# A change to a kernel

A Trainium2 kernel in raw Bass. Each change is traced through the code before it is run; then its result is given, and at the end why.

## The inputs

The reference program's inputs, by name, type and shape:

~~~text
L0_attn_x: float32 [4, 512, 128]
L0_attn_wq: float32 [128, 128]
L0_attn_wk: float32 [128, 128]
L0_attn_wv: float32 [128, 128]
L0_attn_wo: float32 [128, 128]
L0_ffn_wqkv: float32 [2, 128, 1536]
L0_ffn_q_scale: float32 [2, 64]
L0_ffn_k_scale: float32 [2, 64]
L0_ffn_wo: float32 [2, 512, 128]
L0_ffn_ln_g: float32 [2, 128]
L0_ffn_ln_b: float32 [2, 128]
L0_ffn_w1: float32 [2, 128, 682]
L0_ffn_b1: float32 [2, 682]
L0_ffn_w2: float32 [2, 341, 128]
L0_ffn_b2: float32 [2, 128]
L1_attn_w_qkv: float32 [128, 6144]
L1_attn_w_out: float32 [1024, 128]
L1_ffn_router_w: float32 [128, 8]
L1_ffn_router_b: float32 [8]
L1_ffn_W1: float32 [8, 128, 512]
L1_ffn_b1: float32 [8, 512]
L1_ffn_W2: float32 [8, 512, 128]
L1_ffn_b2: float32 [8, 128]
L2_attn_time_mix_k: float32 [1, 1, 128]
L2_attn_time_mix_v: float32 [1, 1, 128]
L2_attn_time_mix_r: float32 [1, 1, 128]
L2_attn_time_decay: float32 [128]
L2_attn_time_first: float32 [128]
L2_attn_Wk: float32 [128, 128]
L2_attn_Wv: float32 [128, 128]
L2_attn_Wr: float32 [128, 128]
L2_attn_Wo: float32 [128, 128]
L2_ffn_Wr: float32 [8, 128]
L2_ffn_Wqkv: float32 [8, 128, 384]
L2_ffn_Wo: float32 [8, 128, 128]
L3_attn_norm_w: float32 [128]
L3_attn_norm_b: float32 [128]
L3_attn_W_in: float32 [256, 128]
L3_attn_b_in: float32 [256]
L3_attn_A: float32 [256, 16]
L3_attn_B_ssm: float32 [256, 16]
L3_attn_C_ssm: float32 [256, 16]
L3_attn_W_out: float32 [128, 256]
L3_attn_b_out: float32 [128]
L3_ffn_gate_w: float32 [64, 128]
L3_ffn_w_gate: float32 [64, 96, 128]
L3_ffn_w_up: float32 [64, 96, 128]
L3_ffn_w_down: float32 [64, 128, 96]
~~~

## The kernel

This version passes the check below. Parts that the changes do not touch are left out, as marked.

~~~python
from contextlib import ExitStack
import concourse.bass as bass
from concourse import mybir
from concourse.alu_op_type import AluOpType as ALU
ACT = mybir.ActivationFunctionType
AX = mybir.AxisListType.X
F32 = mybir.dt.float32
BF16 = mybir.dt.bfloat16
U32 = mybir.dt.uint32
P = 128
B, S, D = 4, 512, 128
TB = S // P
# ... lines 13 to 1005 left out
        after = core.cf[:, C_AFTER:C_AFTER + P].unsqueeze(1).to_broadcast([P, TB, P])
# ... lines 1007 to 1150 left out
                        for u in range(NU):
                            project(b, h + 2, u + 1)
                            turn_probs(b, h, u)
                        look_scores(b, h + 2)
                        if h == 0:
                            pe.wait_ge(added, b + 1)
                        weigh_values(b, h)
                        if h == TURN_AT:
                            turn(pe, core, ln, b + 1, xn, psP, turned)
                    pe.wait_ge(y_ready, b + 1)
                    for t in range(TB):
                        last = pe.transpose(psO[:, t * P:(t + 1) * P], yT[:, t * P:(t + 1) * P], core.ident)
                    last.then_inc(y_turned, 1)
            @block.vector
            def _(dve):
                def mask_look(b, h):
                    dve.wait_ge(look_tanh, b * H + h + 1)
                    dve.scalar_tensor_tensor(out=look[:, :].rearrange("p (t i) -> p t i", t=TB),
                                             in0=th_look[:, :].rearrange("p (t i) -> p t i", t=TB), scalar=1.0,
                                             in1=after, op0=ALU.add, op1=ALU.mult).then_inc(look_ready, 1)
                def lowering(b, h):
                    dve.wait_ge(sum_tanh, b * H + h + 1)
                    dve.scalar_tensor_tensor(out=lower[:, h % 2, :], in0=th_sum[:, :], scalar=1.0, in1=psD[:, :],
                                             op0=ALU.add, op1=ALU.mult).then_inc(lower_ready, 1)
                ln.vector(dve, 0, lambda t: core.X[:, t, :], lambda t: xn[:, t, :])
                mask_look(0, 0)
                lowering(0, 0)
                mask_look(0, 1)
                dve.wait_ge(xt_ready, 1)
                dve.tensor_copy(xT[:, :], xT_next[:, :]).then_inc(xt_moved, 1)
                dve.memset(inv[:, :], 0.0).then_inc(added, 1)
                dve.wait_ge(added, 1)
                with dve.Fori(0, B) as b:
                    def next_tokens(t):
                        return core.X[:, b * TB + TB + t, :]
                    for h in range(H):
                        c = Chain(dve, vec, b * (H * VEC) + h * VEC)
                        if h == LN_AT:
                            ln.statistics(dve, b + 1, next_tokens)
                        if h == LN_AT + 1:
                            ln.finish(dve, b + 1, next_tokens, lambda t: xn[:, t, :])
                        lowering(b, h + 1)
                        dve.wait_ge(lower_ready, b * H + h + 1)
                        for u in range(NU + 1):
                            if u < NU:
                                dve.wait_ge(scores_done, (b * H + h) * NU + u + 1)
                                for i, at in UNITS[u]:
                                    diag = psS[:, u, at + i * P:at + (i + 1) * P]
                                    c(dve.scalar_tensor_tensor(out=diag, in0=lower[:, h % 2, i * P:(i + 1) * P],
                                                               scalar=-0.5, in1=diag, op0=ALU.mult, op1=ALU.add))
                                c.wait()
                                for i, at in UNITS[u]:
                                    last = dve.tensor_reduce(neg_max[:, i:i + 1], psS[:, u, at:at + (i + 1) * P],
                                                             AX, ALU.max, negate=True)
                                last.then_inc(max_ready, 1)
                            if u >= 1:
                                dve.wait_ge(probs_ready, (b * H + h) * NU + u)
                                for i, at in UNITS[u - 1]:
                                    c(dve.reciprocal(inv[:, i:i + 1], sums[:, i:i + 1]))
                                c.wait()
                                for i, at in UNITS[u - 1]:
                                    row = probs[:, u - 1, at:at + (i + 1) * P]
                                    last = dve.tensor_scalar(row, row, inv[:, i:i + 1], None, ALU.mult)
                                last.then_inc(normed, 1)
                        assert c.n == VEC, c.n
                        mask_look(b, h + 2)
                    dve.tensor_copy(xT[:, :], xT_next[:, :]).then_inc(xt_moved, 1)
                    dve.wait_ge(y_turned, b + 1)
                    add_to_stream(dve, core, b, psO[:, :], added)
                    dve.wait_ge(added, b + 2)
def layer0_ffn(nc, core):
    DEPTH, H, DH, WIN = 2, 8, 64, 64
    HALF = D // 2
    HID = 341
    CH = (HID + P - 1) // P
    last_rows = HID - (CH - 1) * P
    K = WIN + P
    QK_SCALE = 8.0
    NU = TB * 2
    HU = H // 2
# ... lines 1231 to 1237 stand in the diff
        def sem(name):
            return core.semaphore(ctx, "L0f_" + name)
        ln = LayerNorm(nc, ctx, "L0f_ln", core)
        w = core.w["L0f"]
        x = sb("x", [P, TB, D])
        h = sb("h", [P, TB, D])
        hT = sb("hT", [P, S])
        table = sb("table", [P, DEPTH, 2, 2, TB * DH])
        scratch = sb("scratch", [P, 2 * HU * K])
        squares = scratch[:, 0:2 * S].rearrange("p (j n) -> p j n", j=2)
        norms = sb("norms", [P, 2, TB, H])
        root = sb("root", [P, 2, TB, H])
        guess = sb("guess", [P, 2, TB, H])
        corr = sb("corr", [P, 2, TB, H])
        inv_norm = sb("inv_norm", [P, 2, TB, H])
        qk = sb("qk", [P, 2, TB, S])
        part = sb("part", [P, 2, S])
        qkT = sb("qkT", [P, 2, HU, S])
        v = sb("v", [P, TB, S])
        v_before = sb("v_before", [WIN, TB, S])
        neg_max = sb("neg_max", [P, TB, H])
        bias = sb("bias", [P, TB, H])
        sums = sb("sums", [P, TB, H])
        inv = sb("inv", [P, TB, H])
        probs = scratch[:, :].rearrange("p (j g k) -> p j g k", j=2, g=HU)
        own_T = qk[:, 1, 0:2, :]
        before_T = qk[0:WIN, 1, 2:4, :]
        o = part[:, 0, :]
        oT = part[:, 1, :]
        gelu = qk[:, 0, 0:CH, :]
        gated = qk[:, 1, 0:CH, :]
        psS = ctx.enter_context(nc.psum_tensor("L0f_psS", [P, 4, S], F32))
        psP = ctx.enter_context(nc.psum_tensor("L0f_psP", [P, 2, S], F32))
        psO = ctx.enter_context(nc.psum_tensor("L0f_psO", [P, S], F32))
        psX = ctx.enter_context(nc.psum_tensor("L0f_psX", [P, S], F32))
        (tables, shifted, half_ready, h_ready, turned, ht_ready, qk_done, squared, vec, v_done, v_ready, squares_used,
         rotated, before_loaded, norms_ready, rooted, inv_ready, k_scaled, q_late, qk_ready,
         qk_turned, qkt_ready, scores_done, bias_ready, probs_ready, own_turned, before_turned,
         own_ready, before_ready, av_done, o_ready, o_turned, ot_ready, y_done, x_ready, a_done, g_done, gelu_ready,
         gated_ready, out_done, added) = (sem(n) for n in (
             "tables shifted half_ready h_ready turned ht_ready qk_done squared vec v_done v_ready squares_used "
             "rotated before_loaded norms_ready rooted inv_ready k_scaled q_late qk_ready "
             "qk_turned qkt_ready scores_done bias_ready probs_ready own_turned before_turned "
             "own_ready before_ready av_done o_ready o_turned ot_ready y_done x_ready a_done g_done gelu_ready "
             "gated_ready out_done added").split())
        VEC = 2 * 20
        shift_in = core.cf[:, C_SHIFT:C_SHIFT + P]
        shift_over = core.cf[:, C_OVER:C_OVER + P]
        def rows(c):
            return P if c < CH - 1 else last_rows
        def halves(ap):
            return ap.rearrange("p (h a d) -> p h a d", h=H, a=2)
        def first_key(t):
            return WIN if t == 0 else 0
        def scores_of(n):
            return psS[:, 2 * (n % 2):2 * (n % 2) + 2, 0:2 * K].rearrange("p b (g k) -> p b g k", g=2)
        with nc.Block() as block:
            @block.sync
            def _(sp):
                load_layer1_weights(core, sp)
                for bl in range(B * DEPTH):
                    sp.wait_ge(v_ready, bl * TB + TB)
                    sp.dma_start(v_before[:, 1:TB, :], v[WIN:P, 0:TB - 1, :]).then_inc(before_loaded, 16)
                    sp.wait_ge(before_loaded, bl * 16 + 16)
            @block.gpsimd
            def _(pool):
                with pool.Fori(0, B * DEPTH) as bl:
                    def add_swapped(n):
                        j, t = KINDS[n]
                        pool.wait_ge(rotated, bl * NQK + n + 1)
                        pool.tensor_tensor(qk[:, j, t, :], qk[:, j, t, :], part[:, n % 2, :],
                                           ALU.add).then_inc(qk_ready, 1)
                    for n in range(TB):
                        add_swapped(n)
                    for t in range(TB):
                        k = qk[:, 1, t, :].rearrange("p (h d) -> p h d", h=H)
                        pool.wait_ge(qk_ready, bl * NPOOL + t + 1)
                        pool.wait_ge(inv_ready, bl * 2 + 1)
                        pool.tensor_tensor(k, k, inv_norm[:, 1, t, :].unsqueeze(2).to_broadcast([P, H, DH]),
                                           ALU.mult).then_inc(k_scaled, 1)
                        if TB + t < NPOOL:
                            add_swapped(TB + t)
            @block.scalar
            def _(act):
# ... lines 1322 to 1329 left out
                with act.Fori(0, B) as b:
                    ln.scalar(act, b * 3)
                    for l in range(DEPTH):
# ... lines 1333 to 1336 left out
                        for n in range(NQK):
                            act.wait_ge(qk_done, bl * NQK + n + 1)
                            if 2 <= n < TB + 2:
                                act.wait_ge(squares_used, bl * TB + n - 1)
                            if n >= TB + 2:
                                act.wait_ge(squared, bl * NQK + n - 1)
# ... lines 1343 to 1355 left out
                        for m in range(NQK):
                            if m == NQK // 2:
                                roots(bl, 0)
                            t = m // 2
                            act.wait_ge(qk_turned, bl * NQK + m + 1)
# ... lines 1361 to 1400 left out
            def _(pe):
# ... lines 1402 to 1464 left out
                with pe.Fori(0, B) as b:
                    for l in range(DEPTH):
# ... lines 1467 to 1478 left out
                        for n in range(NQK):
                            j, t = KINDS[n]
                            if n >= 4:
                                pe.wait_ge(rotated, bl * NQK + n - 3)
                                pe.wait_ge(squared, bl * NQK + n - 3)
# ... lines 1484 to 1491 left out
                        for m in range(NQK):
                            t = m // 2
                            if m % 2:
                                if TB + t < NPOOL:
                                    pe.wait_ge(qk_ready, bl * NPOOL + TB + t + 1)
                                else:
                                    pe.wait_ge(q_late, bl * (NQK - NPOOL) + TB + t - NPOOL + 1)
                                if t >= 1:
                                    pe.wait_ge(qkt_ready, bl * NQK + m - 1)
                            else:
                                pe.wait_ge(k_scaled, bl * TB + t + 1)
                                if t >= 2:
                                    pe.wait_ge(qkt_ready, bl * NQK + m - 3)
                            for g in range(HU):
                                ps = psX[:, g * P:(g + 1) * P] if m % 2 else psP[:, t % 2, g * P:(g + 1) * P]
                                last = pe.transpose(ps, qk[:, 1 - m % 2, t, g * P:(g + 1) * P], core.ident)
                            last.then_inc(qk_turned, 1)
                        pe.wait_ge(qkt_ready, bl * 8 + 8)
                        for n in range(NU + 4):
                            if n < NU:
                                scores(bl, n)
                            if 0 <= n - 1 < NU:
                                turn_probs(bl, n - 1)
                            if 0 <= n - 2 < NU:
                                weigh_values(bl, n - 2)
                            if n - 3 >= 0 and (n - 3) % 2 and n - 3 < NU:
                                turn_out(bl, (n - 3) // 2)
                            if n - 4 >= 0 and (n - 4) % 2:
                                project_out(bl, l, (n - 4) // 2)
                        pe.wait_ge(x_ready, bl * (TB + 1) + TB)
                        shift(0, b)
                        for t in range(TB):
                            pe.wait_ge(ln.ready, b * (3 * TB) + (l + 1) * TB + t + 1)
                            last = pe.transpose(psX[:, t * P:(t + 1) * P], h[:, t, :], core.ident)
                        last.then_inc(turned, 1)
                        pe.wait_ge(ht_ready, bl * 2 + 2)
                        for c in range(CH):
                            ps = psS[:, 3, :] if c == 0 else psP[:, c - 1, :]
                            pe.matmul(ps[0:rows(c), :], w["w1"][:, l, HID + c * P:HID + c * P + rows(c)], hT[:, :],
                                      start=True, stop=True).then_inc(g_done, 1)
                            pe.matmul(psS[0:rows(c), c, :], w["w1"][:, l, c * P:c * P + rows(c)], hT[:, :],
                                      start=True, stop=True).then_inc(a_done, 1)
                        pe.wait_ge(gated_ready, bl * CH + CH)
                        for t in range(TB):
                            out = psO[:, t * P:(t + 1) * P]
                            for c in range(CH):
                                pe.matmul(out, gated[0:rows(c), c, t * P:(t + 1) * P], w["w2"][0:rows(c), l, c, :],
                                          start=c == 0, stop=False)
                            last = pe.matmul(out, core.ones_row, w["b2"][0:1, l, :], start=False, stop=True)
                        last.then_inc(out_done, 1)
            @block.vector
            def _(dve):
                core.wait_weights(dve, "L0f")
                for l in range(DEPTH):
                    for j in range(2):
                        for f in range(2):
                            last = dve.tensor_tensor(
                                table[:, l, j, f, :].rearrange("p (t d) -> p t d", t=TB),
                                w["pos"][:, j, f, :].rearrange("p (t d) -> p t d", t=TB),
                                w["scales"][:, l * 4 + j * 2 + f, :].unsqueeze(1).to_broadcast([P, TB, DH]), ALU.mult)
                last.then_inc(tables, 1)
                dve.wait_ge(tables, 1)
                def inverse(c, bl, j):
                    scale = 1.0 if j else QK_SCALE
                    dve.wait_ge(rooted, bl * 2 + (1 - j) + 1)
                    c(dve.reciprocal(guess[:, j, :, :], root[:, j, :, :]))
                    c.wait()
                    c(dve.tensor_tensor(corr[:, j, :, :], guess[:, j, :, :], guess[:, j, :, :], ALU.mult))
                    c.wait()
                    c(dve.tensor_tensor(corr[:, j, :, :], corr[:, j, :, :], norms[:, j, :, :], ALU.mult))
                    c.wait()
                    c(dve.tensor_scalar(corr[:, j, :, :], corr[:, j, :, :], -0.5 * scale, 1.5 * scale,
                                        ALU.mult, ALU.add))
                    c.wait()
                    dve.tensor_tensor(inv_norm[:, j, :, :], corr[:, j, :, :], guess[:, j, :, :],
                                      ALU.mult).then_inc(inv_ready, 1)
                with dve.Fori(0, B) as b:
                    ln.vector(dve, b * 3, lambda t: core.X[:, b * TB + t, :], lambda t: x[:, t, :])
                    c = Chain(dve, vec, b * VEC)
                    for l in range(DEPTH):
                        bl = b * DEPTH + l
                        if l == 0:
                            dve.wait_ge(ln.ready, b * (3 * TB) + TB)
                        dve.tensor_copy(h[:, :, 0:HALF], x[:, :, 0:HALF]).then_inc(h_ready, 1)
                        for n in range(NQK):
                            j, t = KINDS[n]
                            ps = psS[:, n % 4, :]
                            cos = table[:, l, j, 0, t * DH:(t + 1) * DH].unsqueeze(1).to_broadcast([P, H, DH])
                            sin = table[:, l, j, 1, t * DH:(t + 1) * DH].rearrange("p (a d) -> p a d", a=2)
                            dve.wait_ge(squared, bl * NQK + n + 1)
                            if n < TB:
                                dve.tensor_reduce(norms[:, j, t, :],
                                                  squares[:, n % 2, :].rearrange("p (h d) -> p h d", h=H),
                                                  AX, ALU.add).then_inc(squares_used, 1)
# ... lines 1586 to 1592 stand in the diff
                                                         sin[:, a, :].unsqueeze(1).to_broadcast([P, H, DH // 2]),
                                                         ALU.mult)
                            last.then_inc(rotated, 1)
                            if n >= NPOOL:
                                dve.wait_ge(rotated, bl * NQK + n + 1)
                                dve.tensor_tensor(qk[:, j, t, :], qk[:, j, t, :], part[:, n % 2, :],
                                                  ALU.add).then_inc(q_late, 1)
                            if t == TB - 1:
                                if n < TB:
                                    dve.wait_ge(squares_used, bl * TB + n + 1)
                                dve.tensor_scalar(norms[:, j, :, :], norms[:, j, :, :], 1e-24, None,
                                                  ALU.max).then_inc(norms_ready, 1)
                            if n == TB:
                                inverse(c, bl, 1)
                        inverse(c, bl, 0)
                        dve.wait_ge(inv_ready, bl * 2 + 2)
                        for n in range(NU + 4):
                            if n < NU:
                                t, half = n // 2, n % 2
                                hs = slice(half * HU, half * HU + HU)
                                dve.wait_ge(scores_done, bl * NU + n + 1)
                                c(dve.tensor_reduce(neg_max[:, t, hs].rearrange("p (g b) -> p b g", b=2),
                                                    scores_of(n)[:, :, :, first_key(t):K], AX, ALU.max, negate=True))
                                c.wait()
                                dve.tensor_tensor(bias[:, t, hs], neg_max[:, t, hs], inv_norm[:, 0, t, hs],
                                                  ALU.mult).then_inc(bias_ready, 1)
                            m = n - 1
                            if 0 <= m < NU:
                                dve.wait_ge(own_turned, bl * NU + m + 1)
                                if m >= 2:
                                    dve.wait_ge(av_done, bl * NU + m - 1)
                                dve.tensor_copy(own_T[:, m % 2, :], psP[:, 0, :]).then_inc(own_ready, 1)
                            m = n - 2
                            if m >= 0 and m % 2 and m < NU:
                                t = m // 2
                                dve.wait_ge(av_done, bl * NU + m + 1)
                                dve.wait_ge(probs_ready, bl * NU + m + 1)
                                if t >= 1:
                                    dve.wait_ge(o_turned, bl * TB + t)
                                c(dve.reciprocal(inv[:, t, :], sums[:, t, :]))
                                c.wait()
                                dve.tensor_tensor(o.rearrange("p (h d) -> p h d", h=H),
                                                  psO[:, :].rearrange("p (h d) -> p h d", h=H),
                                                  inv[:, t, :].unsqueeze(2).to_broadcast([P, H, DH]),
                                                  ALU.mult).then_inc(o_ready, 1)
                            m = n - 4
                            if m >= 0 and m % 2:
                                t = m // 2
                                dve.wait_ge(y_done, bl * TB + t + 1)
                                dve.tensor_tensor(x[:, t, :], x[:, t, :], psX[:, 0:D], ALU.add).then_inc(x_ready, 1)
                        dve.wait_ge(x_ready, bl * (TB + 1) + TB)
                        dve.tensor_copy(h[:, :, 0:HALF], x[:, :, 0:HALF]).then_inc(h_ready, 1)
                        dve.wait_ge(h_ready, bl * 2 + 2)
                        dve.wait_ge(half_ready, bl * 2 + 2)
                        ln.vector(dve, b * 3 + 1 + l, lambda t: h[:, t, :], lambda t: h[:, t, :])
                        for k in range(CH):
                            r = rows(k)
                            dve.wait_ge(gelu_ready, bl * CH + k + 1)
                            dve.wait_ge(a_done, bl * CH + k + 1)
                            dve.scalar_tensor_tensor(out=gated[0:r, k, :], in0=psS[0:r, k, :],
                                                     scalar=w["b1"][0:r, l * 2 * CH + k:l * 2 * CH + k + 1],
                                                     in1=gelu[0:r, k, :], op0=ALU.add,
                                                     op1=ALU.mult).then_inc(gated_ready, 1)
                        dve.wait_ge(out_done, bl + 1)
                        dve.tensor_tensor(x[:, :, :], x[:, :, :], psO[:, :].rearrange("p (t d) -> p t d", t=TB),
                                          ALU.add).then_inc(x_ready, 1)
                        dve.wait_ge(x_ready, bl * (TB + 1) + TB + 1)
                    xb = core.X[:, bass.ds(b * TB, TB), :]
                    dve.tensor_tensor(xb, xb, x[:, :, :], ALU.add).then_inc(added, 1)
                    dve.wait_ge(added, b + 1)
                    assert c.n == VEC, c.n
def layer2_ffn(nc, core):
    E, TOPK = 8, 64
    PAIRS = E // 2
    ROT = 32
    SCALE = float(D) ** -0.5
    G = D + 2 * ROT
    BP = P // B
    TOP = 23
    with ExitStack() as ctx:
# ... lines 1673 to 2473 left out
~~~

## The check

Each version is built for the chip and then run in the instruction-level simulator with its race detector on. The run must end, and the outputs must be finite and agree with the reference within bounds. A version can fail by a data race, a semaphore race, a deadlock, NaN or inf, wrong values, a read of memory that it has not written, or a refusal by the build. The simulator fills memory that was never written with NaN and refuses most reads of bytes that still belong to an earlier tile.

## Change 1, to the kernel above

~~~diff
--- before.py
+++ after.py
@@ -1231,7 +1231,7 @@
     NB = NU - 2
     KINDS = [(1, t) for t in range(TB)] + [(0, t) for t in range(TB)]
     NQK = len(KINDS)
-    NPOOL = NQK - 2
+    NPOOL = NQK - 4
     with ExitStack() as ctx:
         def sb(name, shape, dt=F32):
             return ctx.enter_context(nc.sbuf_tensor("L0f_" + name, shape, dt))
@@ -1586,7 +1586,10 @@
                             dve.tensor_tensor(qk[:, j, t, :].rearrange("p (h d) -> p h d", h=H),
                                               ps.rearrange("p (h d) -> p h d", h=H), cos, ALU.mult)
                             if n >= 2:
-                                dve.wait_ge(qk_ready, bl * NPOOL + n - 1)
+                                if n - 2 < NPOOL:
+                                    dve.wait_ge(qk_ready, bl * NPOOL + n - 1)
+                                else:
+                                    dve.wait_ge(q_late, bl * (NQK - NPOOL) + n - 2 - NPOOL + 1)
                             for a in range(2):
                                 last = dve.tensor_tensor(halves(part[:, n % 2, :])[:, :, a, :],
                                                          halves(ps)[:, :, 1 - a, :],
~~~

### Trace

1. Hunk 1: `NPOOL` falls from 6 to 4 (`NQK` = 8). It sets how many swapped adds into `qk` run on gpsimd (`qk_ready`) and how many on vector (`q_late`), plus the strides of both semaphores. Hunk 2: vector's wait before rewriting `part[:, n % 2, :]` uses `qk_ready` for n = 2..5 and `q_late` for n = 6, 7.

2. Increment counts. gpsimd runs `add_swapped(0..3)`; `if TB + t < NPOOL` is 4 + t < 4, never true. So there are 4 `qk_ready` increments per bl, matching stride `bl * NPOOL`. Vector takes `if n >= NPOOL` for n = 4..7, giving 4 `q_late` increments per bl and matching stride `NQK - NPOOL` = 4. Each semaphore has one incrementing engine among the printed lines.

3. Is each `part` slot free before its rewrite? At bl = 0:
   - n = 2 waits `qk_ready` 1 (gpsimd add 0, slot 0), and n = 3 waits 2.
   - n = 4 waits 3 (add 2, slot 0), and n = 5 waits 4 (add 3, slot 1).
   - n = 6 waits `q_late` 0 + 6 - 2 - 4 + 1 = 1, which is the n = 4 add on slot 0. n = 7 waits 2, the n = 5 add on slot 1.

   At bl = 3 the n = 5 wait is 16, the last value gpsimd produces, and n = 7 waits 14 while 16 is the final count. All values are reachable and exact.

4. Do the new vector adds at n = 4, 5 read finished data? They follow `dve.wait_ge(rotated, bl * NQK + n + 1)`, and `rotated` is attached to the last `part` write. Vector is a strict FIFO whose earlier operations, the cos multiply into `qk` and the a = 0 half, precede that write. Operands are fp32 in SBUF, full partitions, both starting at partition 0, so they are legal for vector.

5. Does PE wait for the right q tile? For odd m, `TB + t < NPOOL` is false for every t, so the wait is `q_late` bl * 4 + 4 + t - 4 + 1 = bl * 4 + t + 1. The t-th late add is n = 4 + t, whose `KINDS` entry is (0, t). The transpose reads `qk[:, 0, t, :]`: a match for t = 0..3.

6. Which orderings vanished? Formerly `qk_ready` 5 and 6 came after gpsimd's k scaling of t = 0 and 1. Could PE overwrite psX early at m = 1? PE already waited `k_scaled` bl * 4 + 1 at m = 0, and that follows `inv_ready` from vector's n = 4 trip, so nothing is lost; m = 2 does the same for m = 3.

7. Vector at n = 6, 7 no longer knows that k scaling has begun. What could it hit? It writes `qk[:, 0, 2..3]`, `part` and `norms[:, 0]`. gpsimd scaling touches `qk[:, 1]` and `inv_norm[:, 1]`, so the bytes are disjoint. Its `part` reads ended with add 3, covered by the n = 5 wait. `inverse(c, bl, 0)` writes only the j = 0 slices. The later `own_T` write over `qk[:, 1, 0:2]` waits `own_turned`, which PE raises after all k transposes: `pe.wait_ge(qkt_ready, bl * 8 + 8)` stands between. That chain also covers `inv_norm[:, 1]` being rewritten at the next bl.

8. Deadlock? Vector's n = 4 add precedes `inverse(c, bl, 1)`, and its needs are its own `rotated`. gpsimd scaling needs `inv_ready` bl * 2 + 1 from that inverse. Vector's n = 5..7 trips need `qk_ready` up to 4, and gpsimd issues those adds before any `inv_ready` wait. `inverse(c, bl, 0)` waits for `rooted` bl * 2 + 2; scalar issues `roots(bl, 0)` after qk_turned 1..4, which need `k_scaled` 1, 2 and `q_late` 1, 2. Both `q_late` values come before that inverse. No cycle arises; the old trip to gpsimd from n = 6, 7 has gone. The body of `roots` and the place of `roots(bl, 1)` are left out, and the diff does not alter them.

9. Next-iteration reuse: vector n = 0, 1 rewrite `part` slots last used as `o` and `oT`, after `out_done` and `x_ready`. The former `part` readers n = 6, 7 are vector's own in both versions. PE's psS reuse needs `rotated` and `squared` n - 3, still raised. `gelu` over `qk[:, 0]` comes after PE has consumed all q tiles.

10. `assert c.n == VEC`: per l, 8 from two inverses, 8 maxima and 4 reciprocals make 20, and the late adds use no `c`. The assertion holds.

11. Weighing: counts, slots and tiles agree for the first, middle and last trips. The riskiest access is the n = 6 rewrite of `part` slot 0, closed by `dve.wait_ge(q_late, bl * (NQK - NPOOL) + n - 2 - NPOOL + 1)`. Each sum keeps the same operands, only on another engine. The forecast is a pass; the omitted scalar lines are the remaining uncertainty.

Verdict before the run: it passes the check (chance of passing: 95 in 100).

### Result

The version passed the check.

## Why change 1 passed

A near version deadlocked:

~~~text
DeadlockException: Deadlock detected!
simulate(): machine quiescent with 22 timeline(s) still parked — deadlock:
  core 0 I-4489: parked on SemWait { wait: SyncWait { sync_type: semaphore, id: 146, ant_name: Some("L0f_v_ready"), wait_mode: sem_ge_imm, wait_value: Some(8), wait_reg: None }, receive_overhead_ns: 0 }
  core 0 I-4521: parked on SemWait { wait: SyncWait { sync_type: semaphore, id: 148, ant_name: Some("L0f_rotated"), wait_mode: sem_ge_reg, wait_value: None, wait_reg: Some("Pool_tmp_4518") }, receive_overhead_ns: 35 }
[cut]
~~~

From that version to this one:

~~~diff
--- before.py
+++ after.py
@@ -1587,5 +1587,8 @@
                                               ps.rearrange("p (h d) -> p h d", h=H), cos, ALU.mult)
                             if n >= 2:
-                                dve.wait_ge(qk_ready, bl * NPOOL + n - 1)
+                                if n - 2 < NPOOL:
+                                    dve.wait_ge(qk_ready, bl * NPOOL + n - 1)
+                                else:
+                                    dve.wait_ge(q_late, bl * (NQK - NPOOL) + n - 2 - NPOOL + 1)
                             for a in range(2):
                                 last = dve.tensor_tensor(halves(part[:, n % 2, :])[:, :, a, :],
~~~

The easiest place to break is vector's wait before it rewrites `part[:, n % 2, :]`. With `NPOOL` = 4, gpsimd raises `qk_ready` only 4 times per bl. The adds for n = 4..7 run on vector and raise `q_late`.

The near version kept `dve.wait_ge(qk_ready, bl * NPOOL + n - 1)` for every n. At bl = 0, n = 6 that asks for 5. gpsimd's fifth add belongs to bl = 1 and needs `rotated` 9, which vector raises only after passing that wait. The message names a Pool wait on `L0f_rotated` (I-4521) and a wait on `L0f_v_ready` for 8, which is the sync block's bl = 1 value. Both fit a stall inside bl = 0. The vector wait is not in the printed part, so its being n = 6 is likely, from the code.

Here `if n - 2 < NPOOL` keeps `qk_ready` for n = 2..5, at most 4. n = 6 and 7 wait for `q_late` 1 and 2, the n = 4 and 5 adds on the same `part` slots, already issued on vector. The deciding rule comes from the code: a wait that guards a slot's reuse must be for a count that shows the slot's last reader done, and that count must be reachable before the wait.

The trace in hindsight. The forecast was right. Step 3 decided it, with the counts of step 2. Step 3 is false in "At bl = 3 the n = 5 wait is 16, the last value gpsimd produces" and "16 is the final count": `B * DEPTH` = 8, so bl ends at 7. There the n = 5 wait is 32 and the n = 7 wait is 30, with a final count of 32 on each semaphore. Step 8 is loose, not false, in "Vector's n = 5..7 trips need `qk_ready` up to 4": at bl = 0 only n = 5 needs 4, while n = 6 and 7 wait for `q_late`. Neither changes the conclusion. Step 8 rested on left-out scalar lines, the body of `roots` and the place of `roots(bl, 1)`; the simulator pass settles the absence of a deadlock there. A chip run is not run.

To carry over. When a constant moves loop trips from one engine to another, check for every buffer-reuse wait which engine now reads that slot last, and count whether the awaited semaphore can reach its value within the same iteration.
